# A change to a kernel

A Trainium2 kernel in raw Bass. Each change is traced through the code before it is run; then its result is given, and at the end why.

## The inputs

From the reference program:

~~~python
kernel_name = 'mk_seq_postln_d1_jaxref_r8_44db34'
~~~

The reference program's inputs, by name, type and shape:

~~~text
L0_attn_hidden_states: float32 [2, 1024, 512]
L0_attn_up_w: float32 [128, 512]
L0_attn_gate_w: float32 [128, 512]
L0_attn_local_point: float32 [128]
L0_attn_local_approx_output: float32 [512, 128]
L0_attn_fuse_weight: float32 [512, 128, 6]
L0_attn_discount_factor: float32 [6]
L0_attn_ffn_gate_w: float32 [1248, 512]
L0_attn_ffn_up_w: float32 [1248, 512]
L0_attn_ffn_down_w: float32 [512, 1248]
L0_ffn_c1_w: float32 [16, 512]
L0_ffn_c2_w: float32 [1792, 16]
L0_ffn_w1: float32 [1792, 512]
L0_ffn_w2t: float32 [1792, 512]
~~~

## The kernel

This version passes the check below. Parts that the changes do not touch are left out, as marked.

~~~python
from contextlib import ExitStack
import concourse.bass as bass
from concourse import mybir
F32 = mybir.dt.float32
F16 = mybir.dt.float16
BF16 = mybir.dt.bfloat16
I32 = mybir.dt.int32
U8 = mybir.dt.uint8
ALU = mybir.AluOpType
ACT = mybir.ActivationFunctionType
AX = mybir.AxisListType
P = 128
TOKENS, H, S, G = 2048, 512, 128, 6
F1, F2, RANK, SPARSITY = 1248, 1792, 16, 32
THD, EPS = 2.5, 1e-5
KC = H // P
GT = 512
GROUPS = TOKENS // GT
TPG = GT // P
# ... lines 20 to 23 left out
BLOCKS = F2 // SPARSITY
# ... lines 25 to 27 left out
PB = PICK_COLS // SPARSITY
BPC = P // SPARSITY
# ... lines 30 to 36 left out
TERMS = G + 1
RING = 3
XT_AT = W2_AT
FUSE_AT = XT_AT + 2 * KC * GT
UG_AT = FUSE_AT + (TERMS + 1) * H
TERM_AT = UG_AT + KC * 2 * S
THIRD_XT_AT = TERM_AT + TERMS * GT
assert THIRD_XT_AT + KC * GT <= W1_AT - W1_SLOT
TOP = 13
# ... lines 46 to 52 stand in the diff
SPREAD_TILES = GROUPS * TPG
HT = GT // 2
KH = KC // 2
# ... lines 56 to 68 left out
class Steps:
    def __init__(self, engine, sem):
        self.engine, self.sem, self.n = engine, sem, 0
    def did(self, instruction):
        instruction.then_inc(self.sem, 1)
# ... lines 74 to 80 stand in the diff
            return ctx.enter_context(nc.sbuf_tensor(name, shape, dt))
        def sem(name):
            return ctx.enter_context(nc.semaphore(name))
        big = sb("big", [P, 2 * BIG_WORDS], F16)
        big16, big32 = big[:, :], big[:, :].bitcast(F32)
        rows = sb("rows", [P, GROUPS * TPG, H], F32)
        xs = sb("xs", [P, GROUPS * 2 * KC * GT], F16)
        work = sb("work", [P, 2 * 3072], F16)
        work32 = work[:, :].bitcast(F32)
        c2_stack = sb("c2_stack", [P, F2], BF16)
# ... lines 91 to 98 stand in the diff
        parts = sb("parts", [P, 16], BF16)
        ident16 = sb("ident16", [P, P], BF16)
        first_sums = sb("first_sums", [P, 3 * 2 * 3 * BLK], F16)
        c2_later, c2_last = [const_sb[:, i:i + 1] for i in (2, 3)]
        c1_hi_part, c1_lo_part = [c1_parts[:, :].rearrange("p (k a r) -> p k a r", k=KC, a=2)[:, :, a, :] for a in range(2)]
# ... lines 104 to 109 stand in the diff
        w2_part_max = sc[:, 0:5]
        x_quarter = sc[:, 8:12]
        ug_exp, ug_scale, ug_inv, last_inv = [sc[:, i:i + 1] for i in (12, 13, 14, 4)]
# ... lines 113 to 117 left out
        factor = sc[:, 53:53 + G]
# ... lines 119 to 124 left out
        f_part, f_max, f_exp, f_scale, f_inv = small[:, 4:8], small[:, 27:28], small[:, 28:29], small[:, 29:30], small[:, 30:31]
        fuse_scale = small[:, 31:31 + TERMS]
        u_max, d_max, d_two, k_two, factor_max, silu_first = [small[:, i:i + 1] for i in range(38, 44)]
# ... lines 128 to 130 left out
        fuse_raw = [words(FUSE_AT + (m + 1) * H, H) for m in range(TERMS)]
        ug = words(UG_AT, KC * 2 * S)
        def fuse_part(m, part):
            at = 2 * (FUSE_AT + m * H) + part * H
            return big16[:, at:at + H]
        def term_part(m, part, a=0, n=GT):
            at = 2 * (TERM_AT + m * GT) + part * GT + a
            return big16[:, at:at + n]
        term = [work32[:, i * GT:(i + 1) * GT] for i in range(RING)]
        delta_size = work32[:, RING * GT:(RING + 1) * GT]
# ... lines 141 to 148 left out
        def x_part16(g, part, kc, a=0, n=GT):
            return xs[:, bass.ds(g * (2 * KC * GT) + ((part * KC + kc) * GT + a), n)]
        act32 = [work32[:, j * GT:(j + 1) * GT] for j in range(2)]
        def act_part(pair, j, part, a=0, n=GT):
# ... lines 153 to 198 left out
        def late_part(u, j, part, a=0, n=GT):
            at = 2 * AUX_AT + (u - LATE) * (4 * GT) + (2 * j + part) * GT + a
            return big16[:, at:at + n]
        spread_rows = nc.dram_tensor("spread_rows", [BLOCKS, SPREAD_TILES * P], F16).ap()
        def bank(name):
            return ctx.enter_context(nc.psum_tensor(name, [P, 512], F32))
        pa, pb, pick_a, pick_b = bank("pa"), bank("pb"), bank("pick_a"), bank("pick_b")
        acc = [bank(f"acc{t}") for t in range(TPG)]
        pick_bank = [pick_a, pick_b]
# ... lines 208 to 214 stand in the diff
        w1_in = [sem("w1_in0"), sem("w1_in1")]
        w2_in = [sem(f"w2_in{i}") for i in range(5)]
        out_done = sem("out_done")
# ... lines 218 to 221 left out
        term_used, delta_sized = sem("term_used"), sem("delta_sized")
# ... lines 223 to 230 left out
        factor_ready, fuse_hi, u_copied, xhi_ready = sem("factor_ready"), sem("fuse_hi"), sem("u_copied"), sem("xhi_ready")
        term_hi, c2_cast = sem("term_hi"), sem("c2_cast")
        ug_scaled, ug_hi, ug_lo, last_ready = sem("ug_scaled"), sem("ug_hi"), sem("ug_lo"), sem("last_ready")
        point_negated, warm_ready, ident_ready = sem("point_negated"), sem("warm_ready"), sem("ident_ready")
        sum_copied = sem("sum_copied")
        silu_ready, act_hi = sem("silu_ready"), sem("act_hi")
        w1_hi, w2_hi = sem("w1_hi"), sem("w2_hi")
# ... lines 238 to 244 stand in the diff
        term_scaled, fuse_scaled, c2_rest = sem("term_scaled"), sem("fuse_scaled"), sem("c2_rest")
        max_part, x_scaled, w_scaled, xlo_ready = sem("max_part"), sem("x_scaled"), sem("w_scaled"), sem("xlo_ready")
        w1_lo, w2_lo, swiglu_ready = sem("w1_lo"), sem("w2_lo"), sem("swiglu_ready")
# ... lines 248 to 250 left out
        f_scaled, t_scaled = sem("f_scaled"), sem("t_scaled")
# ... lines 252 to 263 left out
        FUSE_LOADS = ((0, 2), (2, 4), (4, 6), (6, TERMS))
        def u_bank(g):
            return (pa, pick_a)[g % 2]
        def delta_bank(g):
            return (pb, pick_b)[g % 2]
        block = ctx.enter_context(nc.Block())
        @block.sync
        def _(sp):
            def load_first(kc):
                sp.dma_start(xt[0][:, kc * GT:(kc + 1) * GT], x_t[:, kc, 0:GT]).then_inc(xt_in[0][kc], 16)
            def load_xt(g, pieces=range(KC)):
                for kc in pieces:
                    sp.dma_start(xt[g % 3][:, kc * GT:(kc + 1) * GT], x_t[:, kc, g * GT:(g + 1) * GT]).then_inc(xt_in[g][kc], 16)
# ... lines 277 to 292 stand in the diff
            half = C1 // 2 * W1_SLOT
            def load_w1(i):
                sp.dma_start(w1_raw[:, i * half:(i + 1) * half], w1_all[:, i * half:(i + 1) * half]).then_inc(w1_in[i], 16)
            load_w1(0)
            sp.wait_ge(xlo_ready, 1)
            load_xt(3)
            load_w1(1)
            sp.wait_ge(taylor_ready, GROUPS * TPG)
            for i, (c0, c1) in enumerate(W2_PIECES):
                if c0 == 8:
                    sp.wait_ge(xlo_ready, GROUPS)
                if c1 == C2:
                    sp.wait_ge(w1_lo, 3 * C1)
                sp.dma_start(w2_raw[:, c0 * W2_SLOT:c1 * W2_SLOT], w2_all[:, c0 * W2_SLOT:c1 * W2_SLOT]).then_inc(w2_in[i], 16)
            sp.sem_inc(x1t_ready, 1)
            def turn_winner(i):
                sp.wait_ge(winner_ready, i + 1)
                if i:
                    sp.wait_ge(spread_out, 16 * i)
                sp.dma_start(turned, winner[:, (i % 2) * P:(i % 2 + 1) * P], transpose=True).then_inc(winner_turned, 16)
                sp.wait_ge(winner_turned, 16 * (i + 1))
                sp.dma_start(spread_rows[:, i * P:(i + 1) * P], turned[0:BLOCKS, :]).then_inc(spread_out, 16)
            def turn_z(i):
                sp.wait_ge(z_cut, i + 1)
                sp.dma_start(z_stack, z_split, transpose=True).then_inc(z_turned, 16)
            def turn_x1(i):
                g, t = i // TPG, i % TPG
                sp.wait_ge(x1_lo, i + 1)
                for part in range(2):
                    at = (g * 2 + part) * KC * GT
                    dst = xs[:, at:at + KC * GT].rearrange("p (k t) -> p k t", k=KC)[:, :, t * P:(t + 1) * P]
                    sp.dma_start(dst, x1_part[part], transpose=True).then_inc(x1_turned, 16)
            def x1_arrived(i):
                sp.wait_ge(x1_turned, 32 * (i + 1))
                sp.sem_inc(x1t_ready, 1)
# ... lines 328 to 334 left out
            def load_spread(g, h, blocks=range(BPC)):
                at, (c0, c1) = 2 * SPREAD_AT[h], SPREAD_HALVES[h]
                sp.wait_ge(spread_out, 16 * TPG * (g + 1))
                dst = big16[:, at:at + (c1 - c0) * GT].rearrange("p (c t) -> p c t", c=c1 - c0)
                src = spread_rows[:, g * TPG * P:(g + 1) * TPG * P].rearrange("(c b) t -> b c t", b=BPC)
                for b in blocks:
                    sp.dma_start(dst[b * SPARSITY:(b + 1) * SPARSITY, :, :],
                                 src[b:b + 1, c0:c1, :].broadcast_to([SPARSITY, c1 - c0, GT])).then_inc(spread_in[g][h], 16)
            def store_rows(g):
                sp.wait_ge(rows_out, TPG * (g + 1))
# ... lines 345 to 351 left out
            sp.wait_ge(gate_ready, LAST * C1 + 7)
# ... lines 353 to 356 left out
            sp.wait_ge(gate_ready, LAST * C1 + 9)
# ... lines 358 to 361 left out
            def load_next(g, h):
                sp.wait_ge(pb_masked, (g - 1) * U2 + SPREAD_HALVES[h][1] // 2)
# ... lines 364 to 386 left out
            for t in range(TPG):
                tile = (GROUPS - 1) * TPG + t
                if t < TPG - 1:
                    sp.wait_ge(rows_out, tile + 1)
                else:
                    sp.wait_ge(last_row_out, 1)
                sp.dma_start(out[tile * P:(tile + 1) * P, :], rows[:, tile, :]).then_inc(out_done, 16)
            sp.wait_ge(out_done, 16 * (GROUPS - 1 + TPG))
        @block.tensor
        def _(pe):
# ... lines 397 to 422 left out
            def peaks(i, parts, dst):
                pe.wait_ge(max_part, PEAK_PARTS[i])
                if i == 0:
                    pe.wait_ge(ident_ready, 1)
# ... lines 427 to 429 left out
            def group_peaks(g, m):
                if g == 0 and m == 5:
                    return
                elif g == 0 and m is None:
                    pe.wait_ge(terms_ready, G)
# ... lines 435 to 437 left out
                elif g and m == (0, 3, 4, 4)[g]:
                    pe.wait_ge(terms_ready, min(g + 1, GROUPS - 1) * G)
# ... lines 440 to 445 left out
            def up_and_delta(g):
                pe.wait_ge(terms_ready, (g - 1) * G)
                products = ((u_bank(g), 0, u_ready), (delta_bank(g), S, delta_pre_ready))
                for i, (dst, col, done) in enumerate(products if g != 2 else products[::-1]):
# ... lines 450 to 454 left out
                    for kc in range(KC):
                        if i == 0:
                            pe.wait_ge(xt_in[g][kc], 16)
                        mm = nc.tensor.matmul(dst[:, :], ug_v[:, kc, col:col + S], xt[g % 3][:, kc * GT:(kc + 1) * GT],
                                              start=(kc == 0), stop=(kc == KC - 1))
                    mm.then_inc(done, 1)
            def last_products():
                g = GROUPS - 1
                pe.wait_ge(terms_ready, (g - 1) * G)
# ... lines 464 to 466 left out
                for dst, col, done in ((delta_bank(g), S, delta_pre_ready), (u_bank(g), 0, u_ready)):
                    for kc in range(KC):
                        for wp, xp in ((0, 0), (0, 1), (1, 0)):
                            at = kc * 2 * S + col
                            mm = nc.tensor.matmul(dst[:, :], ug_part(wp)[:, at:at + S], x_part16(g, xp, kc),
# ... lines 472 to 485 stand in the diff
                            mm.then_inc(taylor_ready, 1)
                        if g == 0 and m == G and t == 1:
                            group_peaks(0, None)
                    if m < G:
                        mm.then_inc(term_used, 1)
                    group_peaks(g, m)
            def both_products(g, order):
                for part, kc in order:
                    dst, col, done = ((delta_bank(g), S, delta_pre_ready), (u_bank(g), 0, u_ready))[part]
                    if part == 0:
                        if g == 0:
                            pe.wait_ge(ug_in[kc], 16)
                        pe.wait_ge(xt_in[g][kc], 16)
                    mm = nc.tensor.matmul(dst[:, :], ug_v[:, kc, col:col + S], xt[g % 3][:, kc * GT:(kc + 1) * GT],
# ... lines 500 to 506 stand in the diff
            for _ in range(WARM):
                nc.tensor.matmul(acc[0][:, :], warm[:, 0:P], warm, start=True, stop=True)
            both_products(0, [(part, kc) for kc in range(KC) for part in range(2)])
            for g in range(GROUPS):
                if g == 0:
                    both_products(1, [(part, kc) for kc in range(KC) for part in range(2)])
# ... lines 513 to 517 left out
            def z_product(tile, g, t, dst):
                def part(at):
# ... lines 520 to 524 left out
                    for kc in range((at - KC // 2) * 2, (at - KC // 2) * 2 + 2):
                        for xp in range(2):
                            n = (2 - xp) * RANK
                            mm = nc.tensor.matmul(dst[:, 0:n], x_part16(g, xp, kc, t * P, P),
                                                  c1_parts[:, kc * 2 * RANK:kc * 2 * RANK + n],
                                                  start=(kc == 0 and xp == 0), stop=(kc == KC - 1 and xp == 1))
# ... lines 531 to 605 left out
            def second2(g, u, kind, after_first):
                before = g * U2 + u - 1
                for j in range(2):
                    c = (u - 1) * 2 + j if kind != "last" else C2 - 2 + j
                    if j == 0 and before in LOW_BY_DVE:
                        pe.wait_ge(first_lo, LOW_BY_DVE.index(before) + 1)
# ... lines 612 to 701 left out
            for t in range(2):
                second_tile(3, t, acc[t][:, :])
            unit2(3, 5, "none")
            second_tile(3, 2, acc[2][:, :])
# ... lines 706 to 708 left out
            for t in range(2):
                for u in (4, 5):
                    second_tile(u, t, acc[t][:, :])
            for t in range(2):
                second_tile(6, t, acc[t][:, :], done=True)
            for u in (4, 5, 6):
                second_tile(u, 2, acc[2][:, :], done=(u == U2 - 1))
            for h, bank in enumerate(last_halves):
                for u in (4, 5, 6):
                    second_tile(u, TPG - 1, bank, h * HALF, HALF, u == U2 - 1)
        @block.scalar
# ... lines 720 to 729 stand in the diff
                act.activation(fuse_part(m, 0), fuse_raw[m], ACT.Copy, scale=fuse_scale[:, m:m + 1]).then_inc(fuse_hi, 1)
            def x_hi(g, i):
                act.wait_ge(x_scaled, min(g + 1, GROUPS - 1))
                act.activation(xs[:, bass.ds(g * (2 * KC * GT), KC * GT)], xt[i], ACT.Copy,
                               scale=x_scale[:, bass.ds(g, 1)]).then_inc(xhi_ready, 1)
            def make_delta(g):
                act.wait_ge(delta_pre_ready, g + 1)
                if g == 0:
                    act.wait_ge(point_negated, 1)
                else:
                    act.wait_ge(terms_ready, g * G)
# ... lines 741 to 748 stand in the diff
                    act.wait_ge(taylor_ready, g * TPG + t + 1)
                    act.activation(rows[:, g * TPG + t, :], acc[t][:, :], ACT.Copy, scale=t_inv[:, g:g + 1]).then_inc(sum_copied, 1)
            def terms_high(g):
                act.wait_ge(u_ready, g + 1)
                act.wait_ge(term_scaled, g + 1)
                if g:
                    act.wait_ge(term_lo, g * TERMS + 1 - RING)
                act.activation(term[g * TERMS % RING], u_bank(g)[:, :], ACT.Copy, scale=t_in[:, g:g + 1]).then_inc(u_copied, 1)
                for m in range(TERMS):
                    n = g * TERMS + m
                    if m:
                        act.wait_ge(terms_ready, g * G + m)
                    else:
                        act.wait_ge(u_copied, g + 1)
                    if g and m < G:
                        act.wait_ge(term_used, (g - 1) * G + m + 1)
                    elif g:
                        act.wait_ge(taylor_ready, g * TPG)
                    act.activation(term_part(m, 0), term[n % RING], ACT.Copy).then_inc(term_hi, 1)
                    if g == 0 and m < G:
# ... lines 769 to 771 left out
                    if g == 1 and m == 1:
                        act.wait_ge(ug_scaled, 1)
                        act.activation(ug_part(0), ug, ACT.Copy, scale=ug_scale).then_inc(ug_hi, 1)
                    if g == 2 and m == 2:
                        x_hi(1, 1)
                    if g == 2 and m == 5:
                        act.wait_ge(c2_rest, 1)
                        act.activation(c2_round, c2_raw, ACT.Copy).then_inc(c2_cast, 1)
# ... lines 780 to 783 left out
            def w1_high(d0, d1):
                for d in range(d0, d1):
                    s = C1 - 1 - d
                    for k in range(3):
                        if d:
                            act.wait_ge(w1_lo, 3 * (d - 1) + k + 1)
# ... lines 790 to 797 stand in the diff
            make_delta(1)
            copy_sums(0)
            terms_high(1)
            make_delta(2)
            act.wait_ge(c1_scaled, 1)
            act.activation(c1_hi_part, c1_raw, ACT.Copy, scale=c1_scale).then_inc(c1_hi, 1)
            act.wait_ge(c2_in, 16)
            act.activation(c2_round, c2_raw, ACT.Copy).then_inc(c2_cast, 1)
# ... lines 806 to 812 left out
            act.activation(silu_first, disc_sb[:, 0:1], ACT.Silu)
            act.wait_ge(gate_scaled, 1)
            def swiglu(g, u, start=False, tile=None, slots=None):
                pair = g * U1 + u
                for j in range(2):
# ... lines 818 to 821 left out
                    act.activation(act32[j], pa[:, :], ACT.Silu, scale=gate_out[:, bass.ds(g, 1)]).then_inc(silu_ready, 1)
# ... lines 823 to 825 left out
                    act.activation(act_part(pair, j, 0), act32[j], ACT.Copy).then_inc(act_hi, 1)
# ... lines 827 to 830 left out
            def x1_high(tile):
                act.wait_ge(x1_ready, tile + 1)
                act.wait_ge(x1t_ready, tile + 1)
                act.activation(x1_part[0], rows[:, bass.ds(tile, 1), :].rearrange("p a m -> p (a m)"), ACT.Copy,
                               scale=X1_SCALE).then_inc(x1_hi, 1)
            def w2_high(c0, c1):
                act.wait_ge(w_scaled, 2)
                for c in range(c0, c1):
                    for k in range(2):
                        act.wait_ge(w2_lo, c * 2 + (k + 1))
                        act.activation(w2_part(c, k, 0)(0, H), big32[:, bass.ds(c * W2_SLOT + (W2_AT + W2_SHIFT + k * H), H)],
                                       ACT.Copy, scale=w_scale[:, 1:2]).then_inc(w2_hi, 1)
# ... lines 843 to 860 left out
            def sums_high(i):
                kind, at, *k = SUM_JOBS[i]
                act.wait_ge(quad_ready, i + 1)
                if kind == "w":
                    act.activation(w_sum_block(at, SLOT_S3, 0), quad[:, 0:BLK], ACT.Copy)
                    act.activation(w_trio(at, 0), quad[:, BLK:QUAD], ACT.Copy).then_inc(sums_hi, 1)
                else:
                    act.activation(x_sums(at, k[0], 0), quad[:, :], ACT.Copy).then_inc(sums_hi, 1)
# ... lines 869 to 879 left out
            def take_products(n):
# ... lines 881 to 883 left out
                act.activation(p1_and_57[:, 0:HT], pa[:, HT:GT], ACT.Copy).then_inc(p1_taken, 1)
# ... lines 885 to 887 left out
                act.activation(p57_kept, pb[:, :], ACT.Copy).then_inc(p57_taken, 1)
# ... lines 889 to 891 left out
                act.activation(q_kept, pa[:, HT:GT], ACT.Copy).then_inc(q_taken, 1)
            def hidden(g, u):
# ... lines 894 to 901 left out
                for j in range(2):
# ... lines 903 to 905 left out
                    act.activation(late_part(u, j, 0) if late else act_part(GROUPS * U1 + unit, j, 0), act32[j], ACT.Relu,
                                   scale=HID_SCALE)
                    act.activation(act32[j], act32[j], ACT.Relu, scale=HID_SCALE).then_inc(act_hi, 1)
# ... lines 909 to 911 left out
            def scale_row(t):
                tile = (GROUPS - 1) * TPG + t
                act.activation(rows[:, tile, :], rows[:, tile, :], ACT.Identity, bias=row_shift[:, t:t + 1],
                               scale=y[:, t:t + 1]).then_inc(rows_out, 1)
# ... lines 916 to 918 left out
            act.activation(c1_inv, const_sb[:, 4:5], ACT.Sqrt, scale=0.0)
# ... lines 920 to 927 left out
        def _(pool):
            def low(pair, j, n, halves=1):
                pool.wait_ge(act_hi, n + 1)
                nc.gpsimd.tensor_tensor(act_part(pair, j, 1), act32[j], act_part(pair, j, 0), ALU.subtract).then_inc(act_lo, halves)
            def terms_low(g):
# ... lines 933 to 939 stand in the diff
                               x[g * GT:(g + 1) * GT, :].rearrange("(t p) m -> p t m", p=P),
                               accum_op=ALU.add).then_inc(rows_in[g], 16)
# ... lines 942 to 951 left out
            def raise_quad(i):
# ... lines 953 to 979 left out
                if kind == "w":
# ... lines 981 to 986 left out
                    nc.gpsimd.tensor_tensor(blocks[2], blocks[2], blocks[1], ALU.subtract).then_inc(quad_ready, 1)
                else:
# ... lines 989 to 994 left out
                    nc.gpsimd.tensor_tensor(blocks[2], blocks[2], blocks[3], ALU.subtract).then_inc(quad_ready, 1)
            def lower_quad(i):
                kind, at, *k = SUM_JOBS[i]
                pool.wait_ge(sums_hi, i + 1)
                if kind == "w":
                    nc.gpsimd.tensor_tensor(w_sum_block(at, SLOT_S3, 1), quad[:, 0:BLK], w_sum_block(at, SLOT_S3, 0), ALU.subtract)
                    nc.gpsimd.tensor_tensor(w_trio(at, 1), quad[:, BLK:QUAD], w_trio(at, 0), ALU.subtract).then_inc(sums_lo, 1)
                else:
                    nc.gpsimd.tensor_tensor(x_sums(at, k[0], 1), quad[:, :], x_sums(at, k[0], 0), ALU.subtract).then_inc(sums_lo, 1)
            def add_products(n):
# ... lines 1005 to 1007 left out
                nc.gpsimd.tensor_tensor(p1_and_57[:, HT:GT], p57_kept[:, 0:HT], p57_kept[:, HT:GT], ALU.add).then_inc(p57_added, 1)
# ... lines 1009 to 1014 left out
            for n in range(GROUPS * U2):
# ... lines 1016 to 1021 left out
                for j in range(2):
                    m = N1 + n * 2 + j
                    if g == GROUPS - 1 and u >= LATE:
                        pool.wait_ge(act_hi, m + 1)
                        nc.gpsimd.tensor_tensor(late_part(u, j, 1), act32[j], late_part(u, j, 0), ALU.subtract).then_inc(act_lo, 1)
                    elif n not in LOW_BY_DVE:
                        low(GROUPS * U1 + n, j, m)
                    elif j:
                        pool.wait_ge(first_lo, LOW_BY_DVE.index(n) + 1)
                        low(GROUPS * U1 + n, j, m, 2)
        @block.vector
        def _(dve):
# ... lines 1034 to 1039 left out
            def power_scales(m, e, s, inv, signal, top=TOP):
                m, e, s, inv = (a.bitcast(I32) for a in (m, e, s, inv))
                step(v.tensor_scalar(e, m, 0x7F800000, None, ALU.bitwise_and))
                settle()
                step(v.tensor_scalar(e, e, float((127 - 40) << 23), float((127 + 40) << 23), ALU.max, ALU.min))
                settle()
                step(v.tensor_scalar(inv, e, float(-(top << 23)), None, ALU.add))
                v.tensor_scalar(s, e, -1.0, float((254 + top) << 23), ALU.mult, ALU.add).then_inc(signal, 1)
            def take_tile(tile, t, scalar):
                r = rows[:, bass.ds(tile, 1), :].rearrange("p a m -> p (a m)")
                v.scalar_tensor_tensor(out=r, in0=acc[t][:, :], scalar=scalar, in1=r,
                                       op0=ALU.mult, op1=ALU.add).then_inc(banks_added, 1)
# ... lines 1052 to 1055 left out
            def small_constants():
                dve.wait_ge(const_in, 16)
                step(v.tensor_copy(rev_wide[:, :].rearrange("p (b j) -> p b j", j=SPARSITY), rev32.unsqueeze(1).broadcast_to([P, PB, SPARSITY])))
            def rest_c2():
                dve.wait_ge(c2_cast, 1)
                v.scalar_tensor_tensor(out=c2_raw, in0=c2_round, scalar=c2_later, in1=c2_raw,
                                       op0=ALU.mult, op1=ALU.add).then_inc(c2_rest, 1)
            def stack_c2():
                dve.wait_ge(c2_cast, 2)
                v.scalar_tensor_tensor(out=c2_stack[:, :], in0=c2_round, scalar=c2_last, in1=c2_raw,
                                       op0=ALU.mult, op1=ALU.add).then_inc(c2_stacked, 1)
# ... lines 1067 to 1072 left out
            def w1_low(d0, d1):
                for d in range(d0, d1):
                    s = C1 - 1 - d
                    for k in range(3):
                        dve.wait_ge(w1_hi, 3 * d + k + 1)
                        v.scalar_tensor_tensor(out=w1_part(s, k, 1)(0, H), in0=w1_raw[:, s * W1_SLOT + k * H:s * W1_SLOT + (k + 1) * H],
                                               scalar=w_scale[:, 0:1], in1=w1_part(s, k, 0)(0, H),
                                               op0=ALU.mult, op1=ALU.subtract).then_inc(w1_lo, 1)
            def scale_phase1():
                peaks(PEAK_W1, 1, pb)
                power_scales(peak[:, 0:1], w_exp[:, 0:1], w_scale[:, 0:1], w_inv[:, 0:1], w_scaled)
# ... lines 1084 to 1097 left out
                dve.wait_ge(fuse_in[i], 16)
                step(v.tensor_reduce(f_part[:, i:i + 1], words(FUSE_AT + (m0 + 1) * H, (m1 - m0) * H), axis=AX.X, op=ALU.max,
                                     apply_absolute_value=True))
# ... lines 1101 to 1113 stand in the diff
                v.tensor_scalar(fuse_scale[:, 1:TERMS], factor, f_scale, None, ALU.mult).then_inc(fuse_scaled, 1)
            def x_piece(g, kc):
                dve.wait_ge(xt_in[g][kc], 16)
                step(v.tensor_reduce(x_quarter[:, kc:kc + 1], xt[g % 3][:, kc * GT:(kc + 1) * GT], axis=AX.X, op=ALU.max,
                                     apply_absolute_value=True))
            def x_whole(g):
                settle()
                v.tensor_reduce(x_part[:, g:g + 1], x_quarter, axis=AX.X, op=ALU.max).then_inc(max_part, 1)
            def x_max(g):
                for kc in range(KC):
                    dve.wait_ge(xt_in[g][kc], 16)
                v.tensor_reduce(x_part[:, g:g + 1], xt[g % 3], axis=AX.X, op=ALU.max,
                                apply_absolute_value=True).then_inc(max_part, 1)
            def size_u(g):
                dve.wait_ge(u_ready, g + 1)
                step(v.tensor_reduce(u_max, u_bank(g)[:, :], axis=AX.X, op=ALU.max, apply_absolute_value=True))
            def size_ug():
                v.tensor_reduce(ug_max, ug, axis=AX.X, op=ALU.max, apply_absolute_value=True).then_inc(max_part, 1)
            def scale_ug():
                power_scales(peak[:, 2:3], ug_exp, ug_scale, ug_inv, ug_scaled)
            def low_ug():
                dve.wait_ge(ug_hi, 1)
                v.scalar_tensor_tensor(out=ug_part(1), in0=ug, scalar=ug_scale, in1=ug_part(0),
                                       op0=ALU.mult, op1=ALU.subtract).then_inc(ug_lo, 1)
            def scale_last():
                power_scales(peak[:, 0:2], x_exp[:, 2:4], x_scale[:, 2:4], x_inv[:, 2:4], x_scaled)
# ... lines 1140 to 1143 left out
            def size_delta(g):
                dve.wait_ge(delta_sized, g + 1)
                step(v.tensor_reduce(d_max, delta_size, axis=AX.X, op=ALU.max))
            def bound_terms(g):
                settle()
                step(v.tensor_scalar(k_two, d_max, THD, 1.0, ALU.min, ALU.max))
                step(v.tensor_tensor(d_two, d_max, d_max, ALU.mult))
                settle()
                step(v.tensor_tensor(k_two, k_two, k_two, ALU.mult))
                step(v.tensor_tensor(d_two, d_two, d_two, ALU.mult))
                settle()
                step(v.scalar_tensor_tensor(out=d_two, in0=d_two, scalar=1.0, in1=k_two, op0=ALU.max, op1=ALU.mult))
            def bound_sums(g):
# ... lines 1157 to 1161 left out
                v.scalar_tensor_tensor(out=t_part[:, g:g + 1], in0=d_two, scalar=f_inv, in1=u_max, op0=ALU.mult,
                                       op1=ALU.mult).then_inc(max_part, 1)
            def keep_delta(g):
                dve.wait_ge(delta_sized, g + 1)
                step(v.scalar_tensor_tensor(out=u_bank(g)[:, :], in0=delta_size, scalar=THD, in1=delta_bank(g)[:, :],
                                            op0=ALU.is_le, op1=ALU.mult))
            def scale_terms(g):
                at, n, bank = ((0, 2, acc[TPG - 1]), (1, 1, delta_bank(0)), (3, 3, delta_bank(1)), (4, 1, delta_bank(2)))[g]
# ... lines 1170 to 1172 left out
                power_scales(peak[:, n - 1:n], t_exp[:, g:g + 1], t_scale[:, g:g + 1], t_inv[:, g:g + 1], t_scaled)
                dve.wait_ge(t_scaled, g + 1)
                if g == GROUPS - 1:
                    v.scalar_tensor_tensor(out=t_in[:, g:g + 1], in0=t_scale[:, g:g + 1], scalar=f_inv, in1=last_inv,
                                           op0=ALU.mult, op1=ALU.mult).then_inc(term_scaled, 1)
                    return
# ... lines 1179 to 1185 stand in the diff
                    if m == 1:
                        dve.wait_ge(u_copied, g + 1)
                        dve.wait_ge(delta_ready, g + 1)
                    else:
# ... lines 1190 to 1202 stand in the diff
                        between_terms(g, m)
            def fuse_low(m):
                dve.wait_ge(fuse_hi, m + 1)
                v.scalar_tensor_tensor(out=fuse_part(m, 1), in0=fuse_raw[m], scalar=fuse_scale[:, m:m + 1], in1=fuse_part(m, 0),
                                       op0=ALU.mult, op1=ALU.subtract).then_inc(fuse_lo, 1)
# ... lines 1208 to 1217 left out
            def x_low(g):
# ... lines 1219 to 1221 left out
                v.scalar_tensor_tensor(out=lo, in0=xt[g % 3], scalar=x_scale[:, g:g + 1], in1=hi,
                                       op0=ALU.mult, op1=ALU.subtract).then_inc(xlo_ready, 1)
            def scale_c1():
                power_scales(peak[:, 1:2], c1_exp, c1_scale, c1_inv, c1_scaled)
            def low_c1():
# ... lines 1227 to 1255 stand in the diff
            bound_terms(1)
            bound_sums(1)
            x_piece(1, 2)
            x_piece(1, 3)
            x_whole(1)
            dve.wait_ge(small_in, 16)
# ... lines 1262 to 1265 left out
            power_scales(peak[:, 0:1], x_exp[:, 1:2], x_scale[:, 1:2], x_inv[:, 1:2], x_scaled)
# ... lines 1267 to 1271 left out
            size_u(2)
            size_delta(2)
            bound_terms(2)
# ... lines 1275 to 1319 left out
            def normalise(g, signal, tiles=range(TPG), low=None, mask=None):
# ... lines 1321 to 1343 left out
                for t in tiles:
                    v.tensor_scalar(row(g, t), row(g, t), mv[:, t, 0:1], y[:, t:t + 1],
                                    ALU.subtract, ALU.mult).then_inc(signal, 1)
# ... lines 1347 to 1377 left out
            def x1_low(tile):
                dve.wait_ge(x1_hi, tile + 1)
                v.scalar_tensor_tensor(out=x1_part[1], in0=rows[:, bass.ds(tile, 1), :].rearrange("p a m -> p (a m)"),
                                       scalar=X1_SCALE, in1=x1_part[0], op0=ALU.mult, op1=ALU.subtract).then_inc(x1_lo, 1)
            def cut_z(tile, src):
# ... lines 1383 to 1395 left out
                v.tensor_tensor(pieces(6, 2), wide(z_rest, 2), pieces(3, 2), ALU.subtract).then_inc(z_cut, 1)
            def find_hits(tile, k, src):
# ... lines 1398 to 1404 left out
                v.tensor_tensor(h, s, block_max[b].unsqueeze(2).broadcast_to([P, PB, SPARSITY]), ALU.is_equal).then_inc(score_used, 1)
# ... lines 1406 to 1421 left out
            def w2_low(c0, c1):
                dve.wait_ge(w_scaled, 2)
                for c in range(c0, c1):
                    for k in range(2):
                        dve.wait_ge(w2_hi, c * 2 + (k + 1))
                        v.scalar_tensor_tensor(out=w2_part(c, k, 1)(0, H), in0=big32[:, bass.ds(c * W2_SLOT + (W2_AT + W2_SHIFT + k * H), H)],
                                               scalar=w_scale[:, 1:2], in1=w2_part(c, k, 0)(0, H),
                                               op0=ALU.mult, op1=ALU.subtract).then_inc(w2_lo, 1)
# ... lines 1430 to 1541 left out
            def low_first(n):
                pair = GROUPS * U1 + n
                dve.wait_ge(act_hi, N1 + 2 * n + 1)
                v.tensor_tensor(act_part(pair, 0, 1), act32[0], act_part(pair, 0, 0), ALU.subtract).then_inc(first_lo, 1)
# ... lines 1546 to 1572 left out
            def start_root(t):
                settle()
                v.tensor_scalar(ve[:, t:t + 1], mv[:, t, 1:2], EPS, None, ALU.add).then_inc(ve_ready, 1)
# ... lines 1576 to 1588 left out
            def take_half(h):
                r = rows[:, GROUPS * TPG - 1, h * HALF:(h + 1) * HALF]
                dve.wait_ge(sparse_ready, GROUPS * TPG + h)
                v.scalar_tensor_tensor(out=r, in0=last_halves[h], scalar=hid_out, in1=r,
                                       op0=ALU.mult, op1=ALU.add).then_inc(banks_added, 1)
# ... lines 1594 to 1613 left out
            start_root(3)
            invert_root(3)
# ... lines 1616 to 1623 stand in the diff
        piece = p // RANK
        for at, cut in ((0, piece // 3), (2, piece % 3)):
            c[p, at] = -1.0 if cut >= 1 else 0.0
# ... lines 1627 to 1633 stand in the diff
           L0_ffn_c1_w, L0_ffn_c2_w, L0_ffn_w1, L0_ffn_w2t):
    import numpy as np
    import concourse.bacc as bacc
    from concourse import mybir as _mybir
    from concourse.bass_utils import run_bass_kernel_spmd
    a = np.asarray
    X = a(L0_attn_hidden_states).reshape(TOKENS, H)
    def chunks_first(w):
        return w.reshape(-1, P, KC, P).transpose(3, 0, 2, 1)
    def padded(w, axis):
        pad = [(0, 0), (0, 0)]
        pad[axis] = (0, C1 * P - F1)
        return np.pad(w, pad)
    gate, up = (chunks_first(padded(a(w), 0)).reshape(P, C1, H) for w in (L0_attn_ffn_gate_w, L0_attn_ffn_up_w))
    down = padded(a(L0_attn_ffn_down_w), 1).T.reshape(C1, P, H).transpose(1, 0, 2)
    w1 = chunks_first(a(L0_ffn_w1)).reshape(P, C2, H)
    w2 = a(L0_ffn_w2t).reshape(C2, P, H).transpose(1, 0, 2)
    fuse = np.concatenate([a(L0_attn_local_approx_output)[:, :, None], a(L0_attn_fuse_weight)], axis=2)
    ug = np.concatenate([a(L0_attn_up_w), a(L0_attn_gate_w)], axis=0)
    arrays = {
# ... lines 1654 to 1667 stand in the diff
    args = [nc.dram_tensor(f"in_{k}", arrays[k].shape, F32, kind="ExternalInput").ap() for k in INPUTS]
    args.append(nc.dram_tensor("out_0", (TOKENS, H), F32, kind="ExternalOutput").ap())
    program(nc, *args)
    r = run_bass_kernel_spmd(nc, [{f"in_{k}": v for k, v in arrays.items()}], core_ids=[0])
    return r.results[0]["out_0"].reshape(a(L0_attn_hidden_states).shape)
~~~

## The check

Each version is built for the chip and then run in the instruction-level simulator with its race detector on. The run must end, and the outputs must be finite and agree with the reference within bounds. A version can fail by a data race, a semaphore race, a deadlock, NaN or inf, wrong values, a read of memory that it has not written, or a refusal by the build. The simulator fills memory that was never written with NaN and refuses most reads of bytes that still belong to an earlier tile.

## Change 1, to the kernel above

~~~diff
--- before.py
+++ after.py
@@ -46,7 +46,7 @@
 X1_SCALE = 2.0 ** 9
 TOP2 = 12
 HID_SCALE = 2.0 ** -17
-CONST_COLS = 5 + SPARSITY + P
+CONST_COLS = 5 + SPARSITY + P + 1 + G
 PEAK_PARTS = (2, 3, 6, 9, 10, 11, 12)
 PEAK_X1, PEAK_W1, PEAK_W2 = 2, GROUPS + 1, GROUPS + 2
 X_ORDER = (0, 3, 1, 2)
@@ -74,7 +74,7 @@
         self.n += 1
     def settle(self):
         self.engine.wait_ge(self.sem, self.n)
-def program(nc, x, x_t, ug_t, point, discount, fuse_t, w1_all, c1_t, c2_rep, w2_all, consts, out):
+def program(nc, x, x_t, ug_t, fuse_t, w1_all, c1_t, c2_rep, w2_all, consts, out):
     ctx = ExitStack()
     with ctx:
         def sb(name, shape, dt):
@@ -91,8 +91,6 @@
         c1_parts = sb("c1_parts", [P, KC * 2 * RANK], F16)
         const_sb = sb("const_sb", [P, CONST_COLS], F32)
         rev_wide = sb("rev_wide", [P, PICK_COLS], F16)
-        point_sb = sb("point_sb", [P, 1], F32)
-        disc_sb = sb("disc_sb", [P, G], F32)
         sc = sb("sc", [P, 64], F32)
         small = sb("small", [P, 44], F32)
         quad = sb("quad", [P, QUAD], F32)
@@ -104,6 +102,7 @@
         own_rank = const_sb[:, 4:5]
         rev32 = const_sb[:, 5:5 + SPARSITY]
         ident32 = const_sb[:, 5 + SPARSITY:5 + SPARSITY + P]
+        point_sb, disc_sb = const_sb[:, CONST_COLS - 1 - G:CONST_COLS - G], const_sb[:, CONST_COLS - G:]
         peak = sc[:, 5:8]
         x_part, t_part, w_part = parts[:, 0:4], parts[:, 4:8], parts[:, 8:12]
         c1_part, ug_max = parts[:, 12:13], parts[:, 13:14]
@@ -208,7 +207,7 @@
         HALF = H // 2
         last_halves = (acc[TPG - 1][:, 0:HALF], pick_b[:, 0:HALF])
         fuse_in = [sem(f"fuse_in{i}") for i in range(4)]
-        vectors_in, const_in, small_in, c2_in = [sem(n) for n in ("vectors_in", "const_in", "small_in", "c2_in")]
+        const_in, small_in, c2_in = [sem(n) for n in ("const_in", "small_in", "c2_in")]
         ug_in = [sem(f"ug_in{kc}") for kc in range(KC)]
         xt_in = [[sem(f"xt_in{g}_{kc}") for kc in range(KC)] for g in range(GROUPS)]
         rows_in = [sem(f"rows_in{g}") for g in range(GROUPS)]
@@ -238,7 +237,7 @@
         x1_hi, c1_hi = sem("x1_hi"), sem("c1_hi")
         gate_scaled = sem("gate_scaled")
         act_lo, peak_ready, term_lo = sem("act_lo"), sem("peak_ready"), sem("term_lo")
-        first_lo = sem("first_lo")
+        first_lo, first_term_lo = sem("first_lo"), sem("first_term_lo")
         fuse_lo = sem("fuse_lo")
         vstep = sem("vstep")
         delta_ready, terms_ready, banks_added = sem("delta_ready"), sem("terms_ready"), sem("banks_added")
@@ -277,16 +276,15 @@
             def load_fuse(i):
                 m0, m1 = FUSE_LOADS[i]
                 sp.dma_start(words(FUSE_AT + (m0 + 1) * H, (m1 - m0) * H), fuse_t[:, m0 * H:m1 * H]).then_inc(fuse_in[i], 16)
-            load_first(0)
-            load_first(1)
+            for kc in range(KC):
+                load_first(kc)
+            sp.dma_start(const_sb[:, :], consts).then_inc(const_in, 16)
             load_fuse(0)
-            load_first(2)
             load_fuse(1)
-            load_first(3)
+            load_xt(1, range(0, 1))
             load_fuse(2)
             load_fuse(3)
-            sp.dma_start(const_sb[:, :], consts).then_inc(const_in, 16)
-            load_xt(1)
+            load_xt(1, range(1, KC))
             load_xt(2)
             sp.dma_start(c1_raw, c1_t).then_inc(small_in, 16)
             sp.dma_start(c2_raw, c2_rep).then_inc(c2_in, 16)
@@ -472,14 +470,23 @@
                                                   start=(kc == 0 and wp == xp), stop=(kc == KC - 1 and wp == 1))
                     mm.then_inc(done, 1)
             def taylor(g):
+                if g == 0:
+                    pe.wait_ge(term_hi, 1)
+                    pe.wait_ge(fuse_lo, 1)
+                    for t in range(TPG):
+                        for fp in range(2):
+                            nc.tensor.matmul(acc[t][:, :], term_part(0, 0, t * P, P), fuse_part(0, fp), start=(fp == 0), stop=False)
                 for m in range(TERMS):
-                    pe.wait_ge(term_lo, g * TERMS + m + 1)
+                    if g == 0 and m == 0:
+                        pe.wait_ge(first_term_lo, 1)
+                    else:
+                        pe.wait_ge(term_lo, g * TERMS + m + 1)
                     if g == 0:
                         pe.wait_ge(fuse_lo, m + 1)
                     for t in range(TPG):
                         if m == 0 and g:
                             pe.wait_ge(sum_copied, (g - 1) * TPG + t + 1)
-                        for tp, fp in ((0, 0), (0, 1), (1, 0)):
+                        for tp, fp in ((0, 0), (0, 1), (1, 0)) if g or m else ((1, 0),):
                             mm = nc.tensor.matmul(acc[t][:, :], term_part(m, tp, t * P, P), fuse_part(m, fp),
                                                   start=(m == 0 and tp == fp), stop=(m == G and tp == 1))
                         if m == G:
@@ -500,7 +507,7 @@
                                           start=(kc == 0), stop=(kc == KC - 1))
                     if kc == KC - 1:
                         mm.then_inc(done, 1)
-                    if g == 1 and part == 1 and kc == 1:
+                    if g == 1 and part == 0 and kc == 2:
                         pe.wait_ge(delta_ready, 1)
                         peaks(0, [x_part[:, 0:1], t_part[:, 0:1]], acc[TPG - 1])
             pe.wait_ge(warm_ready, 1)
@@ -720,10 +727,9 @@
         def _(act):
             for kc in range(KC):
                 act.dma_start(ug[:, kc * 2 * S:(kc + 1) * 2 * S], ug_t[:, kc * 2 * S:(kc + 1) * 2 * S]).then_inc(ug_in[kc], 16)
-            for dst, src in ((point_sb[:, :], point), (disc_sb[:, :], discount)):
-                act.dma_start(dst, src).then_inc(vectors_in, 16)
-            act.wait_ge(vectors_in, 16 * 2)
-            act.activation(factor, disc_sb[:, :], ACT.Exp, scale=-1.0).then_inc(factor_ready, 1)
+            act.wait_ge(const_in, 16)
+            act.activation(factor, disc_sb, ACT.Exp, scale=-1.0).then_inc(factor_ready, 1)
+            act.activation(ident16[:, :], ident32, ACT.Copy).then_inc(ident_ready, 1)
             def fuse_high(m):
                 if m:
                     act.wait_ge(fuse_lo, m)
@@ -741,8 +747,8 @@
                 if g == GROUPS - 1:
                     act.wait_ge(last_ready, 1)
                 inv = last_inv if g == GROUPS - 1 else 1.0
-                act.activation(delta_size, delta_bank(g)[:, :], ACT.Abs, bias=point_sb[:, 0:1], scale=inv).then_inc(delta_sized, 1)
-                act.activation(delta_bank(g)[:, :], delta_bank(g)[:, :], ACT.Identity, bias=point_sb[:, 0:1],
+                act.activation(delta_size, delta_bank(g)[:, :], ACT.Abs, bias=point_sb, scale=inv).then_inc(delta_sized, 1)
+                act.activation(delta_bank(g)[:, :], delta_bank(g)[:, :], ACT.Identity, bias=point_sb,
                                scale=inv).then_inc(delta_ready, 1)
             def copy_sums(g, tiles=range(TPG)):
                 for t in tiles:
@@ -790,8 +796,6 @@
                         act.activation(w1_part(s, k, 0)(0, H), w1_raw[:, s * W1_SLOT + k * H:s * W1_SLOT + (k + 1) * H],
                                        ACT.Copy, scale=w_scale[:, 0:1]).then_inc(w1_hi, 1)
             make_delta(0)
-            act.wait_ge(const_in, 16)
-            act.activation(ident16[:, :], ident32, ACT.Copy).then_inc(ident_ready, 1)
             act.wait_ge(fuse_scaled, 1)
             fuse_high(0)
             terms_high(0)
@@ -933,7 +937,9 @@
                 for m in range(0 if g else 1, TERMS):
                     n = g * TERMS + m
                     pool.wait_ge(term_hi, n + 1)
-                    nc.gpsimd.tensor_tensor(term_part(m, 1), term[n % RING], term_part(m, 0), ALU.subtract).then_inc(term_lo, 1)
+                    if n == 1:
+                        pool.wait_ge(first_term_lo, 1)
+                    nc.gpsimd.tensor_tensor(term_part(m, 1), term[n % RING], term_part(m, 0), ALU.subtract).then_inc(term_lo, 2 if n == 1 else 1)
             def add_rows(g):
                 pool.wait_ge(sum_copied, (g + 1) * TPG)
                 pool.dma_start(rows[:, g * TPG:(g + 1) * TPG, :],
@@ -1101,13 +1107,24 @@
             def size_factor():
                 dve.wait_ge(factor_ready, 1)
                 step(v.tensor_reduce(factor_max, factor, axis=AX.X, op=ALU.max))
-            def scale_fuse():
+            def scale_fuse_and_bound_first():
+                e, s, inv = (a.bitcast(I32) for a in (f_exp, f_scale, f_inv))
                 settle()
                 step(v.tensor_reduce(f_max, f_part, axis=AX.X, op=ALU.max))
+                step(v.tensor_scalar(k_two, d_max, THD, 1.0, ALU.min, ALU.max))
+                step(v.tensor_tensor(d_two, d_max, d_max, ALU.mult))
                 settle()
                 step(v.scalar_tensor_tensor(out=f_max, in0=factor_max, scalar=1.0, in1=f_max, op0=ALU.max, op1=ALU.mult))
-                settle()
-                power_scales(f_max, f_exp, f_scale, f_inv, f_scaled)
+                step(v.tensor_tensor(k_two, k_two, k_two, ALU.mult))
+                step(v.tensor_tensor(d_two, d_two, d_two, ALU.mult))
+                settle()
+                step(v.tensor_scalar(e, f_max.bitcast(I32), 0x7F800000, None, ALU.bitwise_and))
+                step(v.scalar_tensor_tensor(out=d_two, in0=d_two, scalar=1.0, in1=k_two, op0=ALU.max, op1=ALU.mult))
+                settle()
+                step(v.tensor_scalar(e, e, float((127 - 40) << 23), float((127 + 40) << 23), ALU.max, ALU.min))
+                settle()
+                step(v.tensor_scalar(inv, e, float(-(TOP << 23)), None, ALU.add))
+                v.tensor_scalar(s, e, -1.0, float((254 + TOP) << 23), ALU.mult, ALU.add).then_inc(f_scaled, 1)
             def spread_fuse_scale():
                 dve.wait_ge(f_scaled, 1)
                 step(v.tensor_copy(fuse_scale[:, 0:1], f_scale))
@@ -1179,7 +1196,7 @@
                 v.tensor_tensor(t_in[:, g:g + 1], t_scale[:, g:g + 1], f_inv, ALU.mult).then_inc(term_scaled, 1)
             def first_term_low():
                 dve.wait_ge(term_hi, 1)
-                v.tensor_tensor(term_part(0, 1), term[0], term_part(0, 0), ALU.subtract).then_inc(term_lo, 1)
+                v.tensor_tensor(term_part(0, 1), term[0], term_part(0, 0), ALU.subtract).then_inc(first_term_lo, 1)
             def make_terms(g):
                 for m in range(1, TERMS):
                     n = g * TERMS + m
@@ -1190,13 +1207,13 @@
                         dve.wait_ge(terms_ready, g * G + m - 1)
                     if n >= RING:
                         dve.wait_ge(term_lo, n + 1 - RING)
-                    if n == 1:
-                        first_term_low()
                     if m == 5:
                         keep_delta(g)
                         settle()
                     v.tensor_tensor(term[n % RING], term[(n - 1) % RING], (u_bank if m >= 5 else delta_bank)(g)[:, :],
                                     ALU.mult).then_inc(terms_ready, 1)
+                    if n == 1:
+                        first_term_low()
                     if g == 0:
                         fuse_low(m)
                     else:
@@ -1227,29 +1244,26 @@
                 dve.wait_ge(c1_hi, 1)
                 v.scalar_tensor_tensor(out=c1_lo_part, in0=c1_raw, scalar=c1_scale, in1=c1_hi_part, op0=ALU.mult, op1=ALU.subtract).then_inc(c1_lo, 1)
             v.memset(warm, 0.0).then_inc(warm_ready, 1)
-            x_piece(0, 0)
-            x_piece(0, 1)
+            for kc in range(KC):
+                x_piece(0, kc)
+            x_whole(0)
+            dve.wait_ge(const_in, 16)
+            v.tensor_scalar(point_sb, point_sb, -1.0, None, ALU.mult).then_inc(point_negated, 1)
             fuse_max(0)
-            x_piece(0, 2)
+            size_factor()
             fuse_max(1)
-            dve.wait_ge(vectors_in, 16 * 2)
-            v.tensor_scalar(point_sb[:, 0:1], point_sb[:, 0:1], -1.0, None, ALU.mult).then_inc(point_negated, 1)
-            size_factor()
-            x_piece(0, 3)
-            x_whole(0)
+            size_delta(0)
+            size_u(0)
             fuse_max(2)
-            size_delta(0)
-            bound_terms(0)
-            size_u(0)
             fuse_max(3)
-            scale_fuse()
+            scale_fuse_and_bound_first()
             bound_sums(0)
             spread_fuse_scale()
-            x_piece(1, 0)
             scale_terms(0)
             power_scales(peak[:, 0:1], x_exp[:, 0:1], x_scale[:, 0:1], x_inv[:, 0:1], x_scaled)
             fuse_low(0)
             make_terms(0)
+            x_piece(1, 0)
             x_piece(1, 1)
             size_u(1)
             size_delta(1)
@@ -1616,8 +1630,8 @@
             refine_root(3)
             v.tensor_scalar(row(3, TPG - 1), row(3, TPG - 1), mv[:, TPG - 1, 0:1], y[:, TPG - 1:TPG],
                             ALU.subtract, ALU.mult).then_inc(last_row_out, 1)
-INPUTS = ["x", "x_t", "ug_t", "point", "discount", "fuse_t", "w1_all", "c1_t", "c2_rep", "w2_all", "consts"]
-def constants():
+INPUTS = ["x", "x_t", "ug_t", "fuse_t", "w1_all", "c1_t", "c2_rep", "w2_all", "consts"]
+def constants(point, discount):
     import numpy as np
     c = np.zeros((P, CONST_COLS), np.float32)
     for p in range(P):
@@ -1627,7 +1641,9 @@
             c[p, at + 1] = -1.0 if cut == 2 else 0.0
     c[:, 4] = SPARSITY - np.arange(P) % SPARSITY
     c[:, 5:5 + SPARSITY] = np.arange(SPARSITY, 0, -1)
-    c[:, 5 + SPARSITY:] = np.eye(P)
+    c[:, 5 + SPARSITY:5 + SPARSITY + P] = np.eye(P)
+    c[:, CONST_COLS - 1 - G] = point.reshape(S)
+    c[:, CONST_COLS - G:] = discount.reshape(1, G)
     return c
 def kernel(L0_attn_hidden_states, L0_attn_up_w, L0_attn_gate_w, L0_attn_local_point, L0_attn_local_approx_output,
            L0_attn_fuse_weight, L0_attn_discount_factor, L0_attn_ffn_gate_w, L0_attn_ffn_up_w, L0_attn_ffn_down_w,
@@ -1654,14 +1670,12 @@
         "x": X,
         "x_t": X.T.reshape(KC, P, TOKENS).transpose(1, 0, 2),
         "ug_t": ug.T.reshape(KC, P, 2 * S).transpose(1, 0, 2).reshape(P, -1),
-        "point": a(L0_attn_local_point).reshape(S, 1),
-        "discount": np.tile(a(L0_attn_discount_factor).reshape(1, G), (P, 1)),
         "fuse_t": fuse.transpose(1, 2, 0).reshape(S, -1),
         "w1_all": np.stack([gate, up, down], axis=2).reshape(P, -1),
         "c1_t": a(L0_ffn_c1_w).T.reshape(KC, P, RANK).transpose(1, 0, 2),
         "c2_rep": np.tile(a(L0_ffn_c2_w).T, (COPIES, 1)),
         "w2_all": np.stack([w1, w2], axis=2).reshape(P, -1),
-        "consts": constants(),
+        "consts": constants(a(L0_attn_local_point), a(L0_attn_discount_factor)),
     }
     arrays = {k: np.ascontiguousarray(v) for k, v in arrays.items()}
     nc = bacc.Bacc("TRN2", target_bir_lowering=False, num_devices=1, dynamic_dma_scratch_size=4096)
~~~

### Trace

1. The hunks in order.
 - `CONST_COLS` grows by `1 + G`.
 - `program` loses `point` and `discount`.
 - Tensors `point_sb` and `disc_sb` become slices of `const_sb`.
 - Semaphore `vectors_in` goes and `first_term_lo` arrives.
 - SP load order changes: four x pieces, consts, fuse 0, fuse 1, `xt[1]` piece 0, fuse 2, fuse 3, the rest.
 - `taylor(0)` issues hi·hi and hi·lo of term 0 early into `acc[0..3]`; trip m=0 keeps only (1,0).
 - `peaks(0, ...)` moves to part 0, kc 2 of `both_products(1)`.
 - ACT waits `const_in`, makes `factor`, then `ident16`; the later pair is removed.
 - `make_delta` uses the new slice.
 - Pool at n=1 waits `first_term_lo` and adds 2 to `term_lo`.
 - DVE fuses `scale_fuse` with `bound_terms(0)`.
 - `first_term_low` signals its own semaphore and moves after the first product.
 - DVE opening order changes, with `x_piece(1, 0)` after `make_terms(0)`.
 - Host packing follows.

2. Columns. `CONST_COLS` = 5+32+128+1+6 = 172. `ident32` is 37:165, the point is 172-1-6 = 165:166, the discount is 166:172. The host writes `c[:, 5 + SPARSITY:5 + SPARSITY + P]` = 37:165, `c[:, 165]` from `point.reshape(S)` (S=128=P), and `c[:, 166:]` from a (1,6) row broadcast down 128 rows. `c[:, 5:37]` is unchanged. The contents match. The net payload is 28 bytes added and 4+24 removed per partition, so space closes. `INPUTS` has nine names in the order of the parameters before `out`.

3. Who writes the slices before their first read? The DMA of `const_sb` increments `const_in` by 16 and is the only increment printed. ACT does `act.wait_ge(const_in, 16)` before reading `disc_sb` and `ident32`. DVE does `dve.wait_ge(const_in, 16)` before negating `point_sb` in place. `make_delta(0)` has `act.wait_ge(point_negated, 1)` before using it as bias. Does the in-place negation collide with the ACT reads? It writes bytes 660–663 of each partition; ACT reads 664–687 and 148–659. These are disjoint. Both are fp32 `[P, 1]` or `[P, G]` SBUF operands, legal for both engines. `silu_first` slices `disc_sb[:, 0:1]`, valid on a slice too.

4. SP order. All the loads touched are unconditional and go to separate regions (`xt[0]`, `xt[1]`, fuse words, constants), each with its own semaphore, so nothing depends on which lands first. Each piece of `xt[1]` is loaded once: range(0,1) then range(1,4).

5. DVE opening. `x_piece(0, 0..3)` fills `x_quarter`, `x_whole(0)` settles and gives `max_part` = 1. Then come negation, `fuse_max(0)`, `size_factor` (waits `factor_ready`), `fuse_max(1)`, `size_delta(0)`, `size_u(0)`, `fuse_max(2)`, `fuse_max(3)`. `size_delta(0)` needs `delta_sized` 1 from ACT, which needs `delta_pre_ready` 1 and `point_negated` 1, already issued. PE supplies the former from `both_products(0)`, which needs only `ug_in` and `xt_in[0]` loads and `warm_ready`. No cycle appears.

6. The merged function. After the first settle, `f_part`, `d_max` and `factor_max` are complete, since each is a `step`. Round 1 writes `f_max`, `k_two`, `d_two`. After a settle, round 2 writes `f_max` = max(factor_max,1)·f_max, k², d². After a settle, round 3 writes `e` = f_max & mask and `d_two` = max(d²,1)·k². After a settle, `e` is clamped; after another, `inv` and `s` are written. These are the same formulas, immediates and `TOP` as `power_scales` and `bound_terms`. The Trainium skill warns that a DVE read after a DVE write needs a semaphore; every such pair here has a settle between. `bound_sums(0)` reads `d_two` and `f_inv`. `d_two` has a settle after it. The wait for `f_inv` lies in left-out lines, but the distance from `inv` to that read is the same as before the change.

7. `peaks(0)`. It waits `max_part` 2 and `ident_ready` 1. Count: `x_whole(0)` gives 1, `bound_sums(0)` gives 2. Nothing before `bound_sums(0)` on DVE waits for group 1 products, and `ident_ready` now comes before `make_delta(0)` on ACT. PE itself must pass `xt_in[1][0..2]`, which SP loads without a wait. At the insertion point the open groups are in `pick_a` and `pick_b`; the peaks go to `acc[3]`, another bank, so no clearing of written-bits reaches the open sums. `mm` for kc 2 has no increment, so the later increments at kc 3 stay right.

8. Early matmuls. Could they overwrite the peaks in `acc[3]` while DVE reads them? `scale_terms(0)` reads `acc[TPG - 1]` into `peak`, whose result makes `t_scaled`, then `term_scaled`; ACT waits `term_scaled` before the copy giving `u_copied`, then `term_hi` 1. PE waits `term_hi` 1. The read is finished on every schedule, so there is no bank collision. Operands: `term_part(0, 0)` is covered by `term_hi` 1; `fuse_part(0, 0)` and `fuse_part(0, 1)` by `fuse_lo` 1, since `fuse_low(0)` itself waits `fuse_hi` 1.

9. Accumulation flags. In the early loop fp=0 has start true, fp=1 false, per bank t. In trip m=0 only (1,0) is left: `start=(m == 0 and tp == fp)` is 0≠1, false, and stop is false. The bits are set in each bank by its own early start, and the PE issues nothing else to `acc` between. All three products are added once. At m=1, start is false. At m=6, (1,0) has stop true and gives `taylor_ready`. For g=1, the triple is back and (0,0) starts. The Python conditional binds over the whole tuple `((0,0),(0,1),(1,0)) if g or m else ((1,0),)`, and the second is a one-element tuple, so unpacking works.

10. `term_lo` counts. Old: DVE 1, Pool n=1 → 2. New: Pool n=1 → 2 in one increment, n=2 → 3, n=6 → 7, n=7 → 8. PE m=1 waits 2, m=6 waits 7. An increment of 2 from a Pool instruction already stands in `low(..., 2)`. ACT at g=1 waits 7+1-3 = 5, met by n=4, the last reader of `term[1]` in group 0. `first_term_lo` has one increment and two waits for 1, so it is unambiguous.

11. Ring reuse. DVE n=3 overwrites `term[0]` after `term_lo` ≥ 1. That value now comes only from Pool n=1, which waited `term_hi` 2 (so ACT has read `term[0]`) and `first_term_lo` 1 (so the DVE read is done). DVE n=4 waits 2 and overwrites `term[1]`, read by Pool n=1. Group 1 writes `term_part(0, 1)` from Pool after `term_hi` 8, which follows ACT's wait on `term_used` 1; that increment is on the (1,0) matmul after the early ones. The Trainium skill states matmuls complete in program order, so the early reads are covered too.

12. Does the moved `first_term_low` close a wait cycle? DVE issues term 1 after `u_copied` and `delta_ready`, then waits `term_hi` 1. ACT produces that immediately after `u_copied`, without a DVE term. Pool n=1 waits `term_hi` 2, which needs `terms_ready` 1, already issued. DVE n=3 waits on Pool n=1, which waits only on earlier work. This closes.

13. `x_piece(1, 0)` after `make_terms(0)` writes `x_quarter[0]`; `x_whole(0)` read it long before, with many settles between. `xt[1]` is not refilled by the printed loads: load 3 goes to `xt[0]`. `x_whole(1)` still finds all four quarters.

14. Weighing. No fault was met. The riskiest new access is the early write of `acc[3]`, closed by the chain through `act.wait_ge(term_scaled, g + 1)` to `pe.wait_ge(term_hi, 1)`; next is the `term[0]` reuse, closed by `pool.wait_ge(first_term_lo, 1)`. The residual risk lies in left-out users of the changed order. The forecast is a pass.

Verdict before the run: it passes the check (chance of passing: 91 in 100).

### Result

The version passed the check. It also gave the right result on a Trainium2 chip.

## Why change 1 passed

A near version failed with a semaphore race:

~~~text
SemaphoreRace: Pool (I-5889) increments semaphore 201:term_lo from 1 to 2 and is not ordered after PE (I-396)'s wait for it >= 1, which can be met by DVE (I-6538) (incremented it to 1) and also by this update: on hardware the wait may pass after either.
~~~

From that version to this one:

~~~diff
--- before.py
+++ after.py
@@ -238,5 +238,5 @@
         gate_scaled = sem("gate_scaled")
         act_lo, peak_ready, term_lo = sem("act_lo"), sem("peak_ready"), sem("term_lo")
-        first_lo = sem("first_lo")
+        first_lo, first_term_lo = sem("first_lo"), sem("first_term_lo")
         fuse_lo = sem("fuse_lo")
         vstep = sem("vstep")
@@ -478,5 +478,8 @@
                             nc.tensor.matmul(acc[t][:, :], term_part(0, 0, t * P, P), fuse_part(0, fp), start=(fp == 0), stop=False)
                 for m in range(TERMS):
-                    pe.wait_ge(term_lo, g * TERMS + m + 1)
+                    if g == 0 and m == 0:
+                        pe.wait_ge(first_term_lo, 1)
+                    else:
+                        pe.wait_ge(term_lo, g * TERMS + m + 1)
                     if g == 0:
                         pe.wait_ge(fuse_lo, m + 1)
@@ -935,5 +938,7 @@
                     n = g * TERMS + m
                     pool.wait_ge(term_hi, n + 1)
-                    nc.gpsimd.tensor_tensor(term_part(m, 1), term[n % RING], term_part(m, 0), ALU.subtract).then_inc(term_lo, 1)
+                    if n == 1:
+                        pool.wait_ge(first_term_lo, 1)
+                    nc.gpsimd.tensor_tensor(term_part(m, 1), term[n % RING], term_part(m, 0), ALU.subtract).then_inc(term_lo, 2 if n == 1 else 1)
             def add_rows(g):
                 pool.wait_ge(sum_copied, (g + 1) * TPG)
@@ -1192,5 +1197,5 @@
             def first_term_low():
                 dve.wait_ge(term_hi, 1)
-                v.tensor_tensor(term_part(0, 1), term[0], term_part(0, 0), ALU.subtract).then_inc(term_lo, 1)
+                v.tensor_tensor(term_part(0, 1), term[0], term_part(0, 0), ALU.subtract).then_inc(first_term_lo, 1)
             def make_terms(g):
                 for m in range(1, TERMS):
~~~

The easiest place to break is the moved `first_term_low()`. It now follows the product that raises `terms_ready` to 1. That product lets ACT raise `term_hi` to 2, so without `pool.wait_ge(first_term_lo, 1)` Pool's n = 1 subtraction and DVE's term-0 subtraction can finish in either order.

In the near version both incremented `term_lo`, and PE waited for it >= 1 before using `term_part(0, 1)`. The message names the three: PE's wait, DVE's increment to 1, and Pool's from 1 to 2, which could also meet that wait. Had Pool come first, PE could have read a low half not yet written (not run). The rule, that one wait must not be open to either of two unordered increments, comes from the message and the check.

Here DVE increments `first_term_lo`, which has that one incrementer, and PE waits for it at g = 0, m = 0. Every printed `term_lo` increment is Pool's. `pool.wait_ge(first_term_lo, 1)` and the increment of 2 keep the count from 2 up: `term_lo` >= 1, which before meant only the term-0 low half, now means both term-0 and term-1 low halves are done, so DVE may overwrite `term[0]` at n = 3.

Before the change, `first_term_low()` stood ahead of the product on DVE, so Pool's n = 1 increment, which needs that product through `term_hi` 2, came after it.

The trace in hindsight. The forecast was right. Steps 10 to 12 decided it: one incrementer per semaphore, the counts kept, and no wait cycle.

Step 10 is false in one phrase: "met by n=4, the last reader of `term[1]` in group 0". DVE's product for n = 5 also reads `term[(n - 1) % RING]` = `term[1]`. ACT has already waited for `terms_ready` 5 and 6 in `terms_high(0)`, so the overwrite is still safe.

Steps 6 and 8 rested partly on left-out lines: the wait before `bound_sums(0)` uses `f_inv`, and the read of `acc[TPG - 1]` into `peak`. The simulator pass covers both for the checker, and the right result on the chip agrees. Step 14 ranked the early `acc[3]` write above the semaphore split that the near version's run shows to be the real hazard.

To carry over. When a producer is moved behind the instruction that releases another engine, check whether both still increment the semaphore of one wait; if they are split onto two, recount every threshold on the old one.
